# A change to a kernel

A Trainium2 kernel in raw Bass. Each change is traced through the code before it is run; then its result is given, and at the end why.

## The inputs

From the reference program:

~~~python
kernel_name = 'mk_gnn_preln_d2_gnn_r64_5bf964'
~~~

The reference program's inputs, by name, type and shape:

~~~text
x: float32 [100000, 128]
src: int32 [25000]
dst: int32 [25000]
edge_attr_128: float32 [25000, 128]
edge_weight1: float32 [25000, 1]
L0_gnn_u: float32 [1, 128]
L0_gnn_W1: float32 [256, 128]
L0_gnn_b1: float32 [128]
L0_gnn_g1: float32 [128]
L0_gnn_be1: float32 [128]
L0_gnn_W2: float32 [256, 128]
L0_gnn_b2: float32 [128]
L0_gnn_g2: float32 [128]
L0_gnn_be2: float32 [128]
L1_gnn_Wq: float32 [128, 128]
L1_gnn_bq: float32 [128]
L1_gnn_Wk: float32 [128, 128]
L1_gnn_bk: float32 [128]
L1_gnn_Wv: float32 [128, 128]
L1_gnn_bv: float32 [128]
L1_gnn_Wo: float32 [128, 128]
L1_gnn_bo: float32 [128]
~~~

## The kernel

This version passes the check below. Parts that the changes do not touch are left out, as marked.

~~~python
import concourse.bass as bass
from concourse import mybir
from contextlib import ExitStack
f32 = mybir.dt.float32
i32 = mybir.dt.int32
bf16 = mybir.dt.bfloat16
ALU = mybir.AluOpType
ACT = mybir.ActivationFunctionType
ds = bass.ds
N, E, D, H = 100000, 25000, 128, 8
HD = D // H
LN_EPS, BN_EPS, SM_EPS = 1e-5, 1e-4, 1e-16
T = 16
ROWS = 128 * T
NCH = -(-N // ROWS)
LAST = N - ROWS
DUP = (NCH * ROWS - N) // T
GR = T // 4
TP = 125
TE = 4
CE = TP * TE
ECH = E // CE
NT = E // TP
ROWE = 2 * TP
RE = E // ROWE
# ... lines 26 to 32 stand in the diff
            ahead(c + 1, (c + 1) % turn)
        behind(c, c % turn)
    turns = (chunks - 2) // turn
    ahead(0, 0)
    for c in range(turn):
        straight(c)
    with eng.Fori(1, turns) as i:
        for k in range(turn):
            ahead(turn * i + (k + 1), (k + 1) % turn)
            behind(turn * i + k, k)
    for c in range(turn * turns, chunks):
        straight(c)
def indexed(pool, chunks, waits, copy_indices, transfers):
    def straight(c):
        waits(c, c % 4)
        if c + 1 < chunks:
            copy_indices(c + 1, (c + 1) % 4)
        transfers(c, c % 4)
    turns = (chunks - 2) // 4
    copy_indices(0, 0)
    for c in range(4):
        straight(c)
    with pool.Fori(1, turns) as i:
# ... lines 56 to 59 left out
    for c in range(4 * turns, chunks):
        straight(c)
def paired(eng, chunks, step):
    step(0, 0)
    step(1, 1)
    with eng.Fori(1, chunks // 2) as i:
        for k in range(2):
            step(2 * i + k, k)
    if chunks % 2:
        step(chunks - 1, (chunks - 1) % 2)
def filled(c, s, dmas=1):
    return 8 * dmas * (c - s) + 16 * dmas
def wait_emptied(eng, sema, c, s, dmas=1):
    if not isinstance(c, int) or c >= 2:
        eng.wait_ge(sema, 8 * dmas * (c - s))
def wait_before(eng, sema, c):
    if not isinstance(c, int) or c >= 1:
        eng.wait_ge(sema, c)
def program(nc, x, src, dst, edge_attr, W1, b1, g1, be1, W2, b2, g2, be2, Wq, bq, Wk, bk, Wv, bv, Wo, bo, out):
# ... lines 79 to 84 left out
    with ctx:
        def sb(name, shape, dt=f32):
            return ctx.enter_context(nc.sbuf_tensor(name, shape, dt))[tuple(slice(None) for _ in shape)]
        def sem(name):
            return ctx.enter_context(nc.semaphore(name))
        bank = [ctx.enter_context(nc.psum_tensor(f"bank{i}", [128, 512], f32))[:, :] for i in range(8)]
# ... lines 91 to 105 left out
        mean = sb("mean", [128, NCH * T])
        rstd = sb("rstd", [128, NCH * T])
# ... lines 108 to 113 left out
        xa = [sb(f"xa{s}", [128, T, 128]) for s in range(2)]
        hn = [sb(f"hn{s}", [128, T, 130]) for s in range(2)]
        xp = [sb(f"xp{s}", [128, T, 128]) for s in range(2)]
        buf = [sb(f"buf{i}", [128, 512]) for i in range(14)]
        gram = [sb(f"gram{s}", [TP, TE, 258]) for s in range(2)]
        st = [sb(f"st{s}", [128, T, 6]) for s in range(2)]
        ln = [sb(f"ln{s}", [128, 7, T]) for s in range(2)]
        MSUM, MDIF, M2, SQ, VAR, STD, RS = range(7)
        lnm = [sb(f"lnm{s}", [128, T]) for s in range(2)]
# ... lines 123 to 126 left out
        def moments(dve, s, P, t, n, sums, squares, var, mean_out=None):
# ... lines 128 to 130 left out
            nc.vector.tensor_tensor(w[0:P, M2, 0:t], a[0:P, 0:t, 2], a[0:P, 0:t, 5], ALU.add).then_inc(sums, 1)
            dve.wait_ge(sums, n)
            nc.vector.tensor_scalar(lnm[s][0:P, 0:t], w[0:P, MSUM, 0:t], 0.5, None, ALU.mult)
            nc.vector.tensor_tensor(w[0:P, SQ, 0:t], w[0:P, MDIF, 0:t], w[0:P, MDIF, 0:t], ALU.mult).then_inc(squares, 1)
            dve.wait_ge(squares, n)
            nc.vector.scalar_tensor_tensor(w[0:P, VAR, 0:t], w[0:P, SQ, 0:t], 32.0, w[0:P, M2, 0:t],
                                           ALU.mult, ALU.add).then_inc(var, 1)
        def stddev(s, P, t):
            return nc.scalar.activation(ln[s][0:P, STD, 0:t], ln[s][0:P, VAR, 0:t], ACT.Sqrt,
                                        bias=epsc[0:P, 0:1], scale=1.0 / 128)
        load_w, load_c, load_i = sem("load_w"), sem("load_c"), sem("load_i")
        marks_set, zeroed, drawn, p_masks = sem("marks_set"), sem("zeroed"), sem("drawn"), sem("p_masks")
        v_step, t_done, c_done, rows_st = sem("v_step"), sem("t_done"), sem("c_done"), sem("rows_st")
# ... lines 144 to 151 left out
        with nc.Block() as block:
# ... lines 153 to 174 left out
            def _(pool):
# ... lines 176 to 179 left out
                nc.gpsimd.affine_select(out=ident[:, :], in_=ident[:, :], compare_op=ALU.not_equal, fill=1.0,
                                        base=0, pattern=[[-1, 128]], channel_multiplier=1).then_inc(drawn, 1)
                bv3 = blk[:, :].rearrange("p (h d) -> p h d", h=H)
                nc.gpsimd.affine_select(out=bv3, in_=bv3, compare_op=ALU.is_ge, fill=0.0,
                                        base=0, pattern=[[-HD, H], [0, HD]], channel_multiplier=1).then_inc(drawn, 1)
                pool.wait_ge(drawn, 2)
                nc.gpsimd.affine_select(out=bv3, in_=bv3, compare_op=ALU.is_ge, fill=0.0,
                                        base=HD - 1, pattern=[[HD, H], [0, HD]], channel_multiplier=-1).then_inc(drawn, 1)
                pool.wait_ge(drawn, 3)
            @block.vector
            def _(dve):
                step = [0]
                def chained(ins):
                    step[0] += 1
                    ins.then_inc(v_step, 1)
                    dve.wait_ge(v_step, step[0])
# ... lines 196 to 223 left out
                nc.vector.scalar_tensor_tensor(fl[SC], mk[NTA], SKIP, fl[DF], ALU.mult, ALU.add)
                dve.wait_ge(t_done, 1)
                chained(nc.vector.tensor_copy(row[0:1, 0:200], bank[0][0:1, 0:200]))
                nc.vector.tensor_tensor_scan(row[0:1, 201:201 + RE], row[0:1, RE:2 * RE], row[0:1, 0:RE], 0.0,
                                             ALU.mult, ALU.add).then_inc(c_done, 1)
                dve.wait_ge(t_done, 2)
                chained(nc.vector.scalar_tensor_tensor(fl[CNT], fl[PM], bank[1][0:RE, 0:1], fl[LOC], ALU.mult, ALU.add))
                chained(nc.vector.reciprocal(mk[INV], fl[CNT]))
                nc.vector.tensor_tensor(mk[TCV], mk[INV], mk[TA], ALU.mult).then_inc(p_masks, 1)
                for q, o in enumerate((srci, dsti, scai, tailc)):
                    dve.wait_ge(t_done, 3 + q)
                    for j in range(2):
                        nc.vector.tensor_copy(o[:, :].rearrange("p (r j) -> p j r", j=2)[:, j, :],
                                              bank[2 + q][0:TP, j * 128:j * 128 + RE])
                dve.wait_ge(t_done, 7)
                for q, w in enumerate((wqT, wkT, wvT, woT)):
                    last = nc.vector.tensor_copy(w[:, :], bank[6][:, q * 128:(q + 1) * 128])
                chained(last)
            @block.tensor
            def _(pe):
                pe.wait_ge(drawn, 1)
                pe.wait_ge(v_step, 3)
                nc.tensor.matmul(bank[0][0:1, 0:RE], fl[LOC][:, ROWE - 1:ROWE], ident[0:RE, 0:RE], start=True, stop=True)
                nc.tensor.matmul(bank[0][0:1, RE:2 * RE], fl[PM][:, ROWE - 1:ROWE], ident[0:RE, 0:RE],
                                 start=True, stop=True).then_inc(t_done, 1)
                pe.wait_ge(c_done, 1)
                nc.tensor.matmul(bank[1][0:RE, 0:1], row[0:1, 200:200 + RE], ones[0:1, 0:1],
                                 start=True, stop=True).then_inc(t_done, 1)
                pe.wait_ge(v_step, 4)
                for q, m in enumerate((fl[SF], fl[DF], fl[SC], mk[TA])):
                    for j in range(2):
                        last = nc.tensor.transpose(bank[2 + q][0:TP, j * 128:j * 128 + RE], m[:, j * TP:(j + 1) * TP],
                                                   ident[0:RE, 0:RE])
                    last.then_inc(t_done, 1)
                pe.wait_ge(load_w, 128)
                for q in range(4):
# ... lines 260 to 332 stand in the diff
        b_norm, b_tr, b_ht, b_u, b_put = (sem("b_" + n) for n in ("norm", "tr", "ht", "u", "put"))
        b_bns, b_step, b_col = sem("b_bns"), sem("b_step"), sem("b_col")
        def chunk(c, first=0, n=CE):
            return store[:, ds(c * SLOT + (PAD + first), n)]
        def fetches(pool, index, table, dest, free, idx_sem, load_sems):
            def waits(c, k):
                free(c, k % 2)
                pool.wait_ge(idx_sem, c + 1)
            def copy_indices(c, k):
                nc.gpsimd.tensor_copy(idx[k][:, :], index[:, ds(c * TE, TE)]).then_inc(idx_sem, 1)
            def transfers(c, k):
                for t in range(TE):
                    nc.gpsimd.indirect_dma_start(dest[k % 2][:, t, :], None, table[:, :],
                                                 bass.IndirectOffsetOnAxis(ap=idx[k][:, t:t + 1], axis=0)
                                                 ).then_inc(load_sems[k % 2], 16)
            return waits, copy_indices, transfers
        with nc.Block() as block:
            gx, ea, hT, eT = ([tiles(buf[q + s]) for s in range(2)] for q in (0, 2, 4, 6))
            hT, eT = ([buf[q + s][:, 0:CE] for s in range(2)] for q in (4, 6))
            pT, pA, pU = ([bank[q + s] for s in range(2)] for q in (0, 2, 4))
            @block.sync
            def _(sp):
                def load(c, s):
                    sp.wait_ge(b_tr, c + 1)
                    sp.dma_start(ea[s], edge_attr[ds(c * CE, CE), :].rearrange("(t p) f -> p t f", p=TP)).then_inc(b_attr[s], 16)
                paired(sp, ECH, load)
# ... lines 359 to 364 left out
            def _(dve):
                dve.sem_inc(b_norm, 2)
                def stats(c, s):
                    dve.wait_ge(b_load[s], filled(c, s, TE))
                    for t in range(TE):
                        last = nc.vector.bn_stats(st[s][0:TP, t, :], gx[s][:, t, :])
                    last.then_inc(b_cut, 1)
                    dve.wait_ge(b_cut, c + 1)
                    moments(dve, s, TP, TE, c + 1, b_sums, b_sq, b_var)
                def normalize(c, s):
                    dve.wait_ge(b_std, c + 1)
                    nc.vector.reciprocal(ln[s][0:TP, RS, 0:TE], ln[s][0:TP, STD, 0:TE]).then_inc(b_rs, 1)
                    dve.wait_ge(b_rs, c + 1)
                    for t in range(TE):
                        last = nc.vector.tensor_scalar(gx[s][:, t, :], gx[s][:, t, :], lnm[s][0:TP, t:t + 1],
                                                       ln[s][0:TP, RS, t:t + 1], ALU.subtract, ALU.mult)
                    last.then_inc(b_norm, 1)
                skewed(dve, ECH, stats, normalize)
                def sweep(c, s):
                    dve.wait_ge(b_put, c + 3)
                    nc.vector.bn_stats(bns[:, ds(c * 6, 6)], chunk(c)).then_inc(b_bns, 1)
# ... lines 386 to 395 left out
                nc.vector.tensor_tensor(bn[:, T1:T1 + 1], cols[:, BE1:BE1 + 1], bn[:, 12:13], ALU.subtract).then_inc(b_step, 1)
# ... lines 397 to 399 left out
            def _(act):
                act.sem_inc(b_ht, 2)
                act.sem_inc(b_put, 2)
                def std(c, s):
                    act.wait_ge(b_var, c + 1)
                    stddev(s, TP, TE).then_inc(b_std, 1)
                def evacuate(c, s):
# ... lines 407 to 411 left out
                    nc.scalar.activation(chunk(c), pU[s][:, 0:CE], ACT.Identity, bias=cols[:, B1:B1 + 1]).then_inc(b_put, 1)
                skewed(act, ECH, std, evacuate)
                act.wait_ge(b_col, 1)
                nc.scalar.activation(bn[:, 10:11], bn[:, 9:10], ACT.Sqrt, bias=epsc[:, 1:2]).then_inc(b_col, 1)
            @block.tensor
            def _(pe):
                pe.sem_inc(b_tr, 2)
                pe.sem_inc(b_u, 2)
                def transpose(c, s):
                    pe.wait_ge(b_norm, c + 3)
                    pe.wait_ge(b_attr[s], filled(c, s))
# ... lines 423 to 427 left out
                def project(c, s):
# ... lines 429 to 433 left out
        c_cont = [sem(f"c_cont{s}") for s in range(2)]
        c_exp, c_z = sem("c_exp"), sem("c_z")
        c_elu, c_scan = sem("c_elu"), sem("c_scan")
        def row_load(sp, row, c, to, sema):
            sp.dma_start(to, rows_d[row, ds(c * CE, CE)].partition_broadcast(128)).then_inc(sema, 16)
        with nc.Block() as block:
            cb, xe, z = ([buf[q + s][:, 0:CE] for s in range(2)] for q in (0, 2, 4))
            @block.sync
            def _(sp):
                def load(c, s):
                    sp.wait_ge(c_scan, c + 1)
                    row_load(sp, CONT, c, cb[s], c_cont[s])
                paired(sp, ECH, load)
            @block.scalar
            def _(act):
                def exp(c, s):
                    act.wait_ge(c_elu, c + 1)
                    nc.scalar.activation(xe[s], chunk(c), ACT.Exp, scale=bn[:, S1:S1 + 1], bias=bn[:, T1:T1 + 1]).then_inc(c_exp, 1)
                paired(act, ECH, exp)
            @block.vector
            def _(dve):
                dve.sem_inc(c_elu, 2)
                dve.sem_inc(c_scan, 2)
                def affine(c, s):
                    dve.wait_ge(c_scan, c + 1)
                    nc.vector.tensor_scalar(z[s], chunk(c), bn[:, S1:S1 + 1], bn[:, T1P:T1P + 1],
                                            ALU.mult, ALU.add).then_inc(c_z, 1)
                def scan(c, s):
                    dve.wait_ge(c_exp, c + 1)
                    dve.wait_ge(c_z, c + 1)
                    nc.vector.scalar_tensor_tensor(z[s], xe[s], 1.0, z[s], ALU.min, ALU.max).then_inc(c_elu, 1)
                    dve.wait_ge(c_elu, c + 3)
                    dve.wait_ge(c_cont[s], filled(c, s))
                    dve.wait_ge(c_scan, c + 2)
                    nc.vector.tensor_tensor_scan(chunk(c), cb[s], z[s], store[:, ds(c * SLOT + (PAD + CE - SLOT - 1), 1)],
                                                 ALU.mult, ALU.add).then_inc(c_scan, 1)
                skewed(dve, ECH, affine, scan)
        d_rows = [sem(f"d_rows{s}") for s in range(2)]
        d_mul, d_scan, d_put = sem("d_mul"), sem("d_scan"), sem("d_put")
        with nc.Block() as block:
            nb, tb, ts, full = ([buf[q + s][:, 0:CE] for s in range(2)] for q in (0, 2, 4, 6))
            @block.sync
            def _(sp):
                def load(c, s):
                    sp.wait_ge(d_scan, c + 1)
                    row_load(sp, NOTAIL, c * -1 + (ECH - 1), nb[s], d_rows[s])
                    row_load(sp, TC, c * -1 + (ECH - 1), tb[s], d_rows[s])
                paired(sp, ECH, load)
            @block.vector
            def _(dve):
                nc.vector.memset(full[1][:, 0:1], 0.0).then_inc(d_scan, 2)
                def scale(c, s):
                    dve.wait_ge(d_rows[s], filled(c, s, 2))
# ... lines 487 to 503 left out
        e_xd = [sem(f"e_xd{s}") for s in range(2)]
        e_idx, e_cut, e_sums, e_sq, e_var, e_std, e_rs = (sem("e_" + n) for n in ("idx", "cut", "sums", "sq", "var", "std", "rs"))
        e_norm, e_at, e_relu, e_tr, e_ht, e_y, e_put, e_agg, e_gram = (
            sem("e_" + n) for n in ("norm", "at", "relu", "tr", "ht", "y", "put", "agg", "gram"))
        gram_e = bank[6]
        with nc.Block() as block:
            gx = [tiles(buf[s]) for s in range(2)]
            hT, aT = ([buf[q + s][:, 0:CE] for s in range(2)] for q in (2, 4))
            pT, pA, pU = ([bank[q + s] for s in range(2)] for q in (0, 2, 4))
# ... lines 513 to 519 left out
            def _(sp):
                def keep(c, s):
                    sp.wait_ge(e_load[s], filled(c, s, TE))
                    sp.dma_start(xd_d[ds(c * CE, CE), :].rearrange("(t p) f -> p t f", p=TP), gx[s]).then_inc(e_xd[s], 16)
# ... lines 524 to 527 left out
            def _(dve):
                dve.sem_inc(e_norm, 2)
                dve.sem_inc(e_agg, 2)
                def stats(c, s):
                    dve.wait_ge(e_load[s], filled(c, s, TE))
                    for t in range(TE):
                        last = nc.vector.bn_stats(st[s][0:TP, t, :], gx[s][:, t, :])
                    last.then_inc(e_cut, 1)
                    dve.wait_ge(e_cut, c + 1)
                    moments(dve, s, TP, TE, c + 1, e_sums, e_sq, e_var)
                def normalize(c, s):
                    dve.wait_ge(e_std, c + 1)
                    nc.vector.reciprocal(ln[s][0:TP, RS, 0:TE], ln[s][0:TP, STD, 0:TE]).then_inc(e_rs, 1)
                    dve.wait_ge(e_rs, c + 1)
                    dve.wait_ge(e_gram, c + 1)
                    for t in range(TE):
                        last = nc.vector.tensor_scalar(gram[s][:, t, 0:128], gx[s][:, t, :], lnm[s][0:TP, t:t + 1],
                                                       ln[s][0:TP, RS, t:t + 1], ALU.subtract, ALU.mult)
                    last.then_inc(e_norm, 1)
                    dve.wait_ge(e_tr, c + 3)
                    nc.vector.tensor_tensor(gram[s][:, :, 128:256], pA[s][0:TP, :].rearrange("p (t f) -> p t f", t=TE),
                                            tailc[:, ds(c * TE, TE)].unsqueeze(2).to_broadcast([TP, TE, 128]),
                                            ALU.mult).then_inc(e_agg, 1)
                skewed(dve, ECH, stats, normalize)
            @block.scalar
            def _(act):
                for q in (e_at, e_relu, e_ht, e_put):
                    act.sem_inc(q, 2)
                def ahead(c, s):
                    act.wait_ge(e_var, c + 1)
                    stddev(s, TP, TE).then_inc(e_std, 1)
                    act.wait_ge(e_y, c + 1)
                    nc.scalar.copy(aT[s], chunk(c)).then_inc(e_at, 1)
                def behind(c, s):
                    act.wait_ge(e_tr, c + 3)
                    nc.scalar.activation(hT[s], pT[s][:, 0:CE], ACT.Relu).then_inc(e_ht, 1)
                    nc.scalar.activation(gram[s][:, :, 0:128], gram[s][:, :, 0:128], ACT.Relu).then_inc(e_relu, 1)
                    act.wait_ge(e_y, c + 3)
                    nc.scalar.copy(store[:, ds(2 * c * (SLOT // 2) + PAD, CE)], pU[s][:, 0:CE]).then_inc(e_put, 1)
                skewed(act, ECH, ahead, behind)
            @block.tensor
            def _(pe):
                for q in (e_tr, e_y, e_gram):
                    pe.sem_inc(q, 2)
# ... lines 572 to 582 left out
                def project(c, s):
# ... lines 584 to 594 left out
        f_v, f_p, f_a, f_b = sem("f_v"), sem("f_p"), sem("f_a"), sem("f_b")
# ... lines 596 to 598 left out
        sums = xa[0][:, 13, :]
        with nc.Block() as block:
            @block.vector
            def _(dve):
                step = [0]
                def chained(ins):
                    step[0] += 1
                    ins.then_inc(f_v, 1)
                    dve.wait_ge(f_v, step[0])
# ... lines 608 to 611 left out
                nc.vector.tensor_copy(sums[:, 1:2], bank[6][:, 256:257]).then_inc(f_b, 1)
                dve.wait_ge(f_p, 1)
                nc.vector.tensor_tensor(q1, bank[0][:, 0:128], w2a[:, :], ALU.mult)
                nc.vector.tensor_tensor(q2, bank[0][:, 128:256], w2b[:, :], ALU.mult).then_inc(f_b, 1)
# ... lines 616 to 619 left out
                nc.vector.tensor_tensor(bn[:, 10:11], bn[:, 9:10], bn[:, 12:13], ALU.subtract).then_inc(f_b, 1)
# ... lines 621 to 624 left out
                chained(nc.vector.scalar_tensor_tensor(bn[:, T2:T2 + 1], bn[:, 12:13], bn[:, S2:S2 + 1],
                                                       cols[:, BE2:BE2 + 1], ALU.mult, ALU.add))
                chained(nc.vector.tensor_scalar(bn[:, T2P:T2P + 1], bn[:, T2:T2 + 1], 1.0, None, ALU.add))
# ... lines 628 to 630 left out
                nc.vector.tensor_tensor(w2s[:, :], w2a[:, :], bank[2][:, 0:128], ALU.mult)
                nc.vector.tensor_copy(tB, bank[2][:, 128:256])
                chained(nc.vector.tensor_copy(hi_b, bank[2][:, 128:256]))
                chained(nc.vector.tensor_tensor(r1, tB, hi_b, ALU.subtract))
                chained(nc.vector.tensor_copy(mid_b, r1))
                chained(nc.vector.tensor_tensor(r2, r1, mid_b, ALU.subtract))
                chained(nc.vector.tensor_copy(lo_b, r2))
                for p, part in ((0, hi_b), (32, mid_b), (64, lo_b)):
                    for g in range(4):
                        last = nc.vector.tensor_copy(shift[p:p + 1, g * 128:(g + 1) * 128], part[p:p + 1, :])
                chained(last)
            @block.scalar
            def _(act):
                act.wait_ge(f_b, 3)
                nc.scalar.activation(bn[:, 14:15], bn[:, 10:11], ACT.Sqrt, bias=epsc[:, 1:2]).then_inc(f_a, 1)
            @block.tensor
            def _(pe):
                pe.wait_ge(f_b, 1)
                nc.tensor.matmul(bank[0][:, 0:128], ghh, w2a[:, :], start=True, stop=False)
                nc.tensor.matmul(bank[0][:, 0:128], gah, w2b[:, :], start=False, stop=True)
                nc.tensor.matmul(bank[0][:, 128:256], gaa, w2b[:, :], start=True, stop=True).then_inc(f_p, 1)
                nc.tensor.matmul(bank[1][:, 0:1], w2a[:, :], sums[:, 0:1], start=True, stop=False)
                nc.tensor.matmul(bank[1][:, 0:1], w2b[:, :], sums[:, 1:2], start=False, stop=True)
                pe.wait_ge(f_b, 2)
                nc.tensor.matmul(bank[1][:, 1:2], q1, ones[:, 0:1], start=True, stop=False)
                nc.tensor.matmul(bank[1][:, 1:2], q2, ones[:, 0:1], start=False, stop=True).then_inc(f_p, 1)
                pe.wait_ge(f_b, 4)
                nc.tensor.matmul(bank[2][:, 0:128], ones[:, :], dS, start=True, stop=True)
                nc.tensor.matmul(bank[2][:, 128:256], ones[:, :], dT, start=True, stop=True).then_inc(f_p, 1)
        g_load = [sem(f"g_load{s}") for s in range(2)]
# ... lines 661 to 751 stand in the diff
            def waits(c, k):
                ready(c, k % 2)
                pool.wait_ge(idx_sem, c + 1)
            def copy_indices(c, k):
                nc.gpsimd.tensor_copy(idx[k][:, :], scai[:, ds(c * TE, TE)]).then_inc(idx_sem, 1)
            def transfers(c, k):
                for t in range(TE):
                    nc.gpsimd.indirect_dma_start(out[:, :], bass.IndirectOffsetOnAxis(ap=idx[k][:, t:t + 1], axis=0),
                                                 rows[k % 2][:, t, :], None, bounds_check=N - 1, oob_is_err=False
                                                 ).then_inc(scat_sems[k % 2], 16)
            return waits, copy_indices, transfers
        with nc.Block() as block:
            xe, z = ([buf[q + s][:, 0:CE] for s in range(2)] for q in (0, 2))
            xd, x1, ob = ([tiles(buf[q + s]) for s in range(2)] for q in (4, 6, 8))
            pX = [bank[s] for s in range(2)]
            @block.sync
            def _(sp):
                def load(c, s):
                    sp.wait_ge(h_x1, c + 1)
                    sp.dma_start(xd[s], xd_d[ds(c * CE, CE), :].rearrange("(t p) f -> p t f", p=TP)).then_inc(h_xd[s], 16)
                def keep(c, s):
                    sp.wait_ge(h_x1, c + 3)
                    sp.dma_start(x1_d[ds(c * CE, CE), :].rearrange("(t p) f -> p t f", p=TP), x1[s]).then_inc(h_keep[s], 16)
                skewed(sp, ECH, load, keep)
# ... lines 776 to 778 left out
            def _(act):
                def exp(c, s):
                    act.wait_ge(h_elu, c + 1)
                    nc.scalar.activation(xe[s], chunk(c), ACT.Exp, scale=bn[:, S2:S2 + 1], bias=bn[:, T2:T2 + 1]).then_inc(h_exp, 1)
                paired(act, ECH, exp)
            @block.tensor
            def _(pe):
                pe.sem_inc(h_tr, 2)
# ... lines 787 to 794 left out
            def _(dve):
                dve.sem_inc(h_elu, 2)
                dve.sem_inc(h_x1, 2)
                def elu(c, s):
                    dve.wait_ge(h_tr, c + 1)
                    nc.vector.tensor_scalar(z[s], chunk(c), bn[:, S2:S2 + 1], bn[:, T2P:T2P + 1],
                                            ALU.mult, ALU.add).then_inc(h_z, 1)
                    dve.wait_ge(h_z, c + 1)
                    dve.wait_ge(h_exp, c + 1)
                    nc.vector.scalar_tensor_tensor(z[s], xe[s], 1.0, z[s], ALU.min, ALU.max).then_inc(h_elu, 1)
                def add(c, s):
                    dve.wait_ge(h_tr, c + 3)
                    dve.wait_ge(h_xd[s], filled(c, s))
                    wait_emptied(dve, h_keep[s], c, s)
                    nc.vector.tensor_tensor(x1[s], pX[s][0:TP, :].rearrange("p (t f) -> p t f", t=TE), xd[s], ALU.add).then_inc(h_x1, 1)
                    dve.wait_ge(h_x1, c + 3)
                    wait_emptied(dve, h_scat[s], c, s, TE)
                    nc.vector.tensor_tensor(ob[s], x1[s], bom[0:TP, :].unsqueeze(1).to_broadcast([TP, TE, 128]),
                                            ALU.add).then_inc(h_o, 1)
# ... lines 814 to 821 left out
        i_load, i_x1, i_cont, i_fin = ([sem(f"i_{n}{s}") for s in range(2)] for n in ("load", "x1", "cont", "fin"))
        i_idx, i_sub, i_cut, i_sums, i_sq, i_var, i_std, i_rs = (
            sem("i_" + n) for n in ("idx", "sub", "cut", "sums", "sq", "var", "std", "rs"))
        i_norm, i_tr, i_ht, i_q, i_qs, i_kv, i_kq, i_s, i_nb, i_max, i_diff, i_exp, i_w, i_sum, i_rec, i_attn, i_o, i_xb, i_out = (
            sem("i_" + n) for n in ("norm", "tr", "ht", "q", "qs", "kv", "kq", "s", "nb", "max", "diff", "exp", "w", "sum",
# ... lines 827 to 829 left out
        with nc.Block() as block:
# ... lines 831 to 838 left out
            ee, wv, rr, aa = (quarter(xp[1], k)[:, 0:CE] for k in range(4))
            pHs, pHt, pQ, pK, pV, pS, pO = (bank[k] for k in range(7))
            @block.sync
            def _(sp):
                def load(c, s):
                    sp.wait_ge(i_out, c + 1)
                    sp.dma_start(x1[s], x1_d[ds(c * CE, CE), :].rearrange("(t p) f -> p t f", p=TP)).then_inc(i_x1[s], 16)
                    row_load(sp, CONT, c, cb[s], i_cont[s])
                def keep(c, s):
                    sp.wait_ge(i_out, c + 3)
                    sp.dma_start(fin_d[ds(c * CE, CE), :].rearrange("(t p) f -> p t f", p=TP), fin[s]).then_inc(i_fin[s], 16)
# ... lines 850 to 853 left out
            def _(pool):
# ... lines 855 to 857 left out
                def transfers_and_bias(c, k):
                    transfers(c, k)
                    pool.wait_ge(i_x1[k % 2], filled(c, k % 2))
                    pool.wait_ge(i_out, c + 1)
                    nc.gpsimd.tensor_tensor(xb[k % 2], x1[k % 2], bom[0:TP, :].unsqueeze(1).to_broadcast([TP, TE, 128]),
                                            ALU.add).then_inc(i_xb, 1)
                indexed(pool, ECH, waits, copy_indices, transfers_and_bias)
            @block.vector
            def _(dve):
                dve.sem_inc(i_norm, 2)
                dve.sem_inc(i_out, 2)
# ... lines 869 to 874 left out
                def stats(c, s):
                    dve.wait_ge(i_load[s], filled(c, s, TE))
                    nc.vector.tensor_tensor(gx[s], gx[s], bob[0:TP, :].unsqueeze(1).to_broadcast([TP, TE, 128]),
                                            ALU.subtract).then_inc(i_sub, 1)
                    dve.wait_ge(i_x1[s], filled(c, s))
                    for t in range(TE):
                        nc.vector.bn_stats(st[s][0:TP, TE + t, :], x1[s][:, t, :])
                    dve.wait_ge(i_sub, c + 1)
                    for t in range(TE):
                        last = nc.vector.bn_stats(st[s][0:TP, t, :], gx[s][:, t, :])
                    last.then_inc(i_cut, 1)
                    dve.wait_ge(i_cut, c + 1)
                    moments(dve, s, TP, 2 * TE, c + 1, i_sums, i_sq, i_var)
                    dve.wait_ge(i_std, c + 1)
                    nc.vector.reciprocal(ln[s][0:TP, RS, 0:2 * TE], ln[s][0:TP, STD, 0:2 * TE]).then_inc(i_rs, 1)
                    dve.wait_ge(i_rs, c + 1)
                    dve.wait_ge(i_tr, c + 1)
                    for t in range(TE):
                        nc.vector.tensor_scalar(gx[s][:, t, :], gx[s][:, t, :], lnm[s][0:TP, t:t + 1],
                                                ln[s][0:TP, RS, t:t + 1], ALU.subtract, ALU.mult)
                        last = nc.vector.tensor_scalar(hd[s][:, t, :], x1[s][:, t, :], lnm[s][0:TP, TE + t:TE + t + 1],
                                                       ln[s][0:TP, RS, TE + t:TE + t + 1], ALU.subtract, ALU.mult)
                    last.then_inc(i_norm, 1)
                def attend(c, s):
                    dve.wait_ge(i_cont[s], filled(c, s))
# ... lines 900 to 903 left out
                    nc.vector.scalar_tensor_tensor(kq, pK[:, 0:CE], cols[:, BK:BK + 1], qs, ALU.add, ALU.mult).then_inc(i_kq, 1)
                    dve.wait_ge(i_s, c + 1)
                    dve.wait_ge(i_nb, c + 2)
                    nc.vector.tensor_tensor_scan(mx[s][:, 1:CE + 1], nb, pS[:, 0:CE], mx[1 - s][:, CE:CE + 1],
                                                 ALU.add, ALU.max).then_inc(i_max, 1)
# ... lines 909 to 929 left out
            def _(act):
                def std(c, s):
                    act.wait_ge(i_var, c + 1)
                    stddev(s, TP, 2 * TE).then_inc(i_std, 1)
# ... lines 934 to 944 left out
            def _(pe):
# ... lines 946 to 953 left out
                def project(c, s):
# ... lines 955 to 967 left out
        j_load, j_scat = ([sem(f"j_{n}{s}") for s in range(2)] for n in ("load", "scat"))
        j_idx = sem("j_idx")
        with nc.Block() as block:
            rows = [tiles(buf[s]) for s in range(2)]
            @block.sync
            def _(sp):
                def load(c, s):
                    wait_emptied(sp, j_scat[s], c, s, TE)
                    sp.dma_start(rows[s], fin_d[ds(c * CE, CE), :].rearrange("(t p) f -> p t f", p=TP)).then_inc(j_load[s], 16)
# ... lines 977 to 1001 left out
~~~

## The check

Each version is built for the chip and then run in the instruction-level simulator with its race detector on. The run must end, and the outputs must be finite and agree with the reference within bounds. A version can fail by a data race, a semaphore race, a deadlock, NaN or inf, wrong values, a read of memory that it has not written, or a refusal by the build. The simulator fills memory that was never written with NaN and refuses most reads of bytes that still belong to an earlier tile.

## Change 1, to the kernel above

~~~diff
--- before.py
+++ after.py
@@ -26,7 +26,30 @@
 PAD = 16
 SLOT = 512
 BIG = 1.0e30
+BL = 4
 SKIP = 131072.0
+def pipelined(eng, chunks, stages, turn=4):
+    lag = max(stage[0] for stage in stages)
+    def straight(n):
+        for l, step in stages:
+            if 0 <= n - l < chunks:
+                step(n - l, (n - l) % turn)
+    first, last = -(-(lag + turn) // turn), (chunks - 1) // turn
+    for n in range(first * turn):
+        straight(n)
+    with eng.Fori(first - 1, last - 1) as i:
+        for k in range(turn):
+            for l, step in stages:
+                step(turn * i + (turn + k - l), (k - l) % turn)
+    for n in range(last * turn, chunks + lag):
+        straight(n)
+def nth(c, back=0):
+    return c + (5 - back)
+def loaded(c, k, dmas=1):
+    return 4 * dmas * (c - k) + 16 * dmas
+def wait_stored(eng, sema, c, k, dmas=1):
+    if not isinstance(c, int) or c >= 4:
+        eng.wait_ge(sema, 4 * dmas * (c - k))
 def skewed(eng, chunks, ahead, behind, turn=2):
     def straight(c):
         if c + 1 < chunks:
@@ -260,73 +283,88 @@
                     last = nc.tensor.transpose(bank[6][:, q * 128:(q + 1) * 128], wraw[q], ident[:, :])
                 last.then_inc(t_done, 1)
         gram_h = bank[7]
-        a_load = [sem(f"a_load{s}") for s in range(2)]
-        a_cut, a_sums, a_sq, a_var, a_std, a_rs = (sem("a_" + n) for n in ("cut", "sums", "sq", "var", "std", "rs"))
+        xin = [xa[0], xa[1], xp[0], xp[1]]
+        AT = 10
+        a_load = [sem(f"a_load{k}") for k in range(4)]
+        a_cut, a_sums, a_sq, a_var, a_std, a_rs, a_nm = (sem("a_" + n) for n in ("cut", "sums", "sq", "var", "std", "rs", "nm"))
         a_norm, a_relu, a_gram, a_kept = (sem("a_" + n) for n in ("norm", "relu", "gram", "kept"))
         def base(c):
             return LAST if isinstance(c, int) and c == NCH - 1 else c * ROWS
         with nc.Block() as block:
             @block.sync
             def _(sp):
-                def load(c, s):
-                    sp.wait_ge(a_norm, c + 1)
-                    sp.dma_start(xa[s][:, :, :],
-                                 x[ds(base(c), ROWS), :].rearrange("(p j) f -> p j f", j=T)).then_inc(a_load[s], 16)
-                paired(sp, NCH, load)
+                def load(c, k):
+                    sp.wait_ge(a_norm, nth(c, 4))
+                    sp.wait_ge(a_relu, nth(c, 4))
+                    sp.dma_start(xin[k][:, :, :],
+                                 x[ds(base(c), ROWS), :].rearrange("(p j) f -> p j f", j=T)).then_inc(a_load[k], 16)
+                pipelined(sp, NCH, [(0, load)])
             @block.vector
             def _(dve):
-                dve.sem_inc(a_norm, 2)
-                def stats(c, s):
-                    dve.wait_ge(a_load[s], filled(c, s))
+                dve.sem_inc(a_norm, 4)
+                def stats(c, k):
+                    s = k % 2
+                    dve.wait_ge(a_load[k], loaded(c, k))
                     for j in range(T):
-                        last = nc.vector.bn_stats(st[s][:, j, :], xa[s][:, j, :])
+                        last = nc.vector.bn_stats(st[s][:, j, :], xin[k][:, j, :])
                     last.then_inc(a_cut, 1)
                     dve.wait_ge(a_cut, c + 1)
-                    dve.wait_ge(a_kept, c + 1)
+                    dve.wait_ge(a_kept, nth(c, 2))
+                    dve.wait_ge(a_relu, nth(c, 2))
                     moments(dve, s, 128, T, c + 1, a_sums, a_sq, a_var)
-                def normalize(c, s):
+                def normalize(c, k):
+                    s = k % 2
                     dve.wait_ge(a_std, c + 1)
                     nc.vector.reciprocal(ln[s][:, RS, :], ln[s][:, STD, :]).then_inc(a_rs, 1)
                     dve.wait_ge(a_rs, c + 1)
-                    dve.wait_ge(a_gram, c + 1)
-                    for j in range(T):
-                        last = nc.vector.tensor_scalar(hn[s][:, j, 0:128], xa[s][:, j, :], lnm[s][:, j:j + 1],
+                    nc.vector.scalar_tensor_tensor(ln[s][:, SQ, 0:AT], lnm[s][:, 0:AT], -1.0, ln[s][:, RS, 0:AT],
+                                                   ALU.mult, ALU.mult).then_inc(a_nm, 1)
+                    dve.wait_ge(a_gram, nth(c, 2))
+                    for j in range(AT, T):
+                        last = nc.vector.tensor_scalar(hn[s][:, j, 0:128], xin[k][:, j, :], lnm[s][:, j:j + 1],
                                                        ln[s][:, RS, j:j + 1], ALU.subtract, ALU.mult)
                     last.then_inc(a_norm, 1)
-                skewed(dve, NCH, stats, normalize)
+                pipelined(dve, NCH, [(0, stats), (1, normalize)])
             @block.gpsimd
             def _(pool):
-                pool.sem_inc(a_kept, 2)
-                def keep(c, s):
+                pool.sem_inc(a_kept, 4)
+                def keep(c, k):
                     pool.wait_ge(a_rs, c + 1)
-                    nc.gpsimd.tensor_copy(mean[:, ds(c * T, T)], lnm[s][:, :])
-                    nc.gpsimd.tensor_copy(rstd[:, ds(c * T, T)], ln[s][:, RS, :]).then_inc(a_kept, 1)
-                paired(pool, NCH, keep)
+                    nc.gpsimd.tensor_copy(mean[:, ds(c * T, T)], lnm[k % 2][:, :])
+                    nc.gpsimd.tensor_copy(rstd[:, ds(c * T, T)], ln[k % 2][:, RS, :]).then_inc(a_kept, 1)
+                pipelined(pool, NCH, [(0, keep)])
             @block.scalar
             def _(act):
-                def std(c, s):
+                act.sem_inc(a_relu, 4)
+                def std(c, k):
                     act.wait_ge(a_var, c + 1)
-                    stddev(s, 128, T).then_inc(a_std, 1)
-                def relu(c, s):
-                    act.wait_ge(a_norm, c + 3)
-                    nc.scalar.activation(hn[s][:, :, 0:128], hn[s][:, :, 0:128], ACT.Relu).then_inc(a_relu, 1)
+                    stddev(k % 2, 128, T).then_inc(a_std, 1)
+                def relu(c, k):
+                    s = k % 2
+                    act.wait_ge(a_nm, c + 1)
+                    act.wait_ge(a_gram, nth(c, 2))
+                    for j in range(AT):
+                        nc.scalar.activation(hn[s][:, j, 0:128], xin[k][:, j, :], ACT.Relu,
+                                             scale=ln[s][:, RS, j:j + 1], bias=ln[s][:, SQ, j:j + 1])
+                    act.wait_ge(a_norm, nth(c))
+                    nc.scalar.activation(hn[s][:, AT:T, 0:128], hn[s][:, AT:T, 0:128], ACT.Relu).then_inc(a_relu, 1)
                     if isinstance(c, int) and c == NCH - 1:
-                        act.wait_ge(a_relu, c + 1)
+                        act.wait_ge(a_relu, nth(c))
                         nc.scalar.activation(hn[s][0:DUP, :, 0:129], hn[s][0:DUP, :, 0:129], ACT.Relu,
                                              scale=-1.0).then_inc(a_relu, 1)
-                skewed(act, NCH, std, relu)
+                pipelined(act, NCH, [(0, std), (1, relu)])
             @block.tensor
             def _(pe):
-                pe.sem_inc(a_gram, 2)
+                pe.sem_inc(a_gram, 4)
                 nc.tensor.matmul(gram_h[:, 0:129], zrow[0:1, 0:128], zrow[0:1, 0:129], start=True, stop=False)
-                def products(c, s):
-                    last_chunk = isinstance(c, int) and c == NCH - 1
-                    pe.wait_ge(a_relu, c + (2 if last_chunk else 1))
+                def products(c, k):
+                    s, last_chunk = k % 2, isinstance(c, int) and c == NCH - 1
+                    pe.wait_ge(a_relu, nth(c, -1 if last_chunk else 0))
                     for j in range(T):
                         last = nc.tensor.matmul(gram_h[:, 0:129], hn[s][:, j, 0:128], hn[s][:, j, 0:129], start=False,
                                                 stop=last_chunk and j == T - 1)
                     last.then_inc(a_gram, 1)
-                paired(pe, NCH, products)
+                pipelined(pe, NCH, [(0, products)])
         b_load = [sem(f"b_load{s}") for s in range(2)]
         b_attr = [sem(f"b_attr{s}") for s in range(2)]
         b_idx, b_cut, b_sums, b_sq, b_var, b_std, b_rs = (sem("b_" + n) for n in ("idx", "cut", "sums", "sq", "var", "std", "rs"))
@@ -661,91 +699,98 @@
         g_store = [sem(f"g_store{s}") for s in range(2)]
         g_norm, g_xp, g_tr, g_ht, g_y, g_exp, g_elu, g_sum = (
             sem("g_" + n) for n in ("norm", "xp", "tr", "ht", "y", "exp", "elu", "sum"))
+        def group(n, back=0):
+            return n + (9 - back)
         with nc.Block() as block:
-            hT, xe, wv = ([buf[q + s] for s in range(2)] for q in (0, 2, 4))
-            pT, pY = ([bank[q + s] for s in range(2)] for q in (0, 2))
+            hT, xe = ([buf[q + b] for b in range(4)] for q in (0, 4))
+            wv = [buf[8 + b] for b in range(2)]
+            pT, pY = ([bank[q + b] for b in range(4)] for q in (0, 4))
             @block.sync
             def _(sp):
-                def load(c, s):
-                    sp.wait_ge(g_norm, GR * c + GR)
-                    sp.wait_ge(g_xp, GR * c + GR)
+                def load(c, k):
+                    s = k % 2
+                    sp.wait_ge(g_norm, GR * c + (GR + 4))
+                    sp.wait_ge(g_xp, GR * c + (GR + 4))
                     sp.dma_start(xa[s][:, :, :],
                                  x[ds(base(c), ROWS), :].rearrange("(p j) f -> p j f", j=T)).then_inc(g_load[s], 16)
-                def keep(c, s):
-                    sp.wait_ge(g_sum, GR * c + GR)
+                def keep(c, k):
+                    s = k % 2
+                    sp.wait_ge(g_sum, GR * c + (GR + 8))
                     first = DUP if isinstance(c, int) and c == NCH - 1 else 0
                     sp.dma_start(out[ds(base(c) + first * T, ROWS - first * T), :].rearrange("(p j) f -> p j f", j=T),
                                  xp[s][first:128, :, :]).then_inc(g_store[s], 16)
-                skewed(sp, NCH, load, keep)
+                pipelined(sp, NCH, [(0, load), (2, keep)], turn=2)
                 for s in range(2):
                     sp.wait_ge(g_store[s], 16 * ((NCH + 1 - s) // 2))
             @block.gpsimd
             def _(pool):
-                pool.sem_inc(g_xp, 2 * GR)
+                pool.sem_inc(g_xp, 8)
                 def add_bias(c, s):
                     pool.wait_ge(g_load[s], filled(c, s))
                     wait_emptied(pool, g_store[s], c, s)
                     nc.gpsimd.tensor_tensor(xp[s][:, :, :], xa[s][:, :, :],
                                             bom[:, :].unsqueeze(1).to_broadcast([128, T, 128]), ALU.add).then_inc(g_xp, GR)
-                paired(pool, NCH, add_bias)
+                pipelined(pool, NCH, [(0, add_bias)], turn=2)
             @block.vector
             def _(dve):
-                dve.sem_inc(g_norm, 2 * GR)
-                dve.sem_inc(g_elu, 2)
-                def normalize(c, s):
-                    dve.wait_ge(g_load[s], filled(c, s))
-                    dve.wait_ge(g_tr, GR * c + GR)
-                    for j in range(T):
-                        last = nc.vector.tensor_scalar(hn[s][:, j, 0:128], xa[s][:, j, :], mean[:, ds(c * T + j, 1)],
-                                                       rstd[:, ds(c * T + j, 1)], ALU.subtract, ALU.mult)
-                        if j % 4 == 3:
-                            last.then_inc(g_norm, 1)
-                def combine(c, s):
-                    dve.wait_ge(g_xp, GR * c + 3 * GR)
-                    for g in range(GR):
-                        n, b = GR * c + g, g % 2
-                        dve.wait_ge(g_exp, n + 3)
-                        nc.vector.scalar_tensor_tensor(wv[b][:, :], xe[b][:, :], 1.0, pY[b][:, :], ALU.min, ALU.max).then_inc(g_elu, 1)
-                        dve.wait_ge(g_elu, n + 3)
-                        o = xp[s][:, g * 4:(g + 1) * 4, :].rearrange("p t f -> p (t f)")
-                        nc.vector.tensor_tensor(o, wv[b][:, :], o, ALU.add).then_inc(g_sum, 1)
-                skewed(dve, NCH, normalize, combine)
+                for q in (g_norm, g_elu, g_sum):
+                    dve.sem_inc(q, 8)
+                def normalize(n, k):
+                    s, g = k // GR, k % GR
+                    dve.wait_ge(g_load[s], 2 * (n - k) + 16)
+                    dve.wait_ge(g_tr, group(n, 8))
+                    for j in range(4 * g, 4 * g + 4):
+                        last = nc.vector.tensor_scalar(hn[s][:, j, 0:128], xa[s][:, j, :], mean[:, ds(4 * n + (j - 4 * g), 1)],
+                                                       rstd[:, ds(4 * n + (j - 4 * g), 1)], ALU.subtract, ALU.mult)
+                    last.then_inc(g_norm, 1)
+                def combine(n, k):
+                    s, g, b = k // GR, k % GR, k % 4
+                    dve.wait_ge(g_exp, group(n))
+                    dve.wait_ge(g_sum, group(n, 2))
+                    nc.vector.scalar_tensor_tensor(wv[k % 2][:, :], xe[b][:, :], 1.0, pY[b][:, :], ALU.min, ALU.max).then_inc(g_elu, 1)
+                def add(n, k):
+                    s, g = k // GR, k % GR
+                    dve.wait_ge(g_elu, group(n))
+                    dve.wait_ge(g_xp, group(n + (GR - 1 - g)))
+                    o = xp[s][:, g * 4:(g + 1) * 4, :].rearrange("p t f -> p (t f)")
+                    nc.vector.tensor_tensor(o, wv[k % 2][:, :], o, ALU.add).then_inc(g_sum, 1)
+                pipelined(dve, NCH * GR, [(0, normalize), (BL, combine), (BL + 1, add)], turn=2 * GR)
             @block.scalar
             def _(act):
                 for q in (g_ht, g_exp):
-                    act.sem_inc(q, 2)
+                    act.sem_inc(q, 8)
                 def relu(n, k):
-                    b = k % 2
-                    act.wait_ge(g_tr, n + 2 * GR + 1)
-                    act.wait_ge(g_y, n + 1)
+                    b = k % 4
+                    act.wait_ge(g_tr, group(n))
+                    act.wait_ge(g_y, group(n, 4))
                     nc.scalar.activation(hT[b][:, :], pT[b][:, :], ACT.Relu).then_inc(g_ht, 1)
                 def exp(n, k):
-                    b = k % 2
-                    act.wait_ge(g_y, n + 3)
-                    act.wait_ge(g_elu, n + 1)
+                    b = k % 4
+                    act.wait_ge(g_y, group(n))
+                    act.wait_ge(g_elu, group(n, 4))
                     nc.scalar.activation(xe[b][:, :], pY[b][:, :], ACT.Exp, bias=epsc[:, 2:3]).then_inc(g_exp, 1)
-                skewed(act, NCH * GR, relu, exp, turn=2 * GR)
+                pipelined(act, NCH * GR, [(0, relu), (2, exp)], turn=2 * GR)
             @block.tensor
             def _(pe):
-                pe.sem_inc(g_tr, 2 * GR)
-                pe.sem_inc(g_y, 2)
+                for q in (g_tr, g_y):
+                    pe.sem_inc(q, 8)
                 def transpose(n, k):
-                    b, s, g = k % 2, k // GR % 2, k % GR
-                    pe.wait_ge(g_norm, n + 2 * GR + 1)
-                    pe.wait_ge(g_ht, n + 1)
+                    b, s, g = k % 4, k // GR, k % GR
+                    pe.wait_ge(g_norm, group(n))
+                    pe.wait_ge(g_ht, group(n, 4))
                     for t in range(4):
                         last = nc.tensor.transpose(pT[b][:, t * 128:(t + 1) * 128], hn[s][:, 4 * g + t, 0:128], ident[:, :])
                     last.then_inc(g_tr, 1)
                 def project(n, k):
-                    b = k % 2
-                    pe.wait_ge(g_elu, n + 1)
+                    b = k % 4
+                    pe.wait_ge(g_elu, group(n, 4))
                     nc.tensor.matmul(pY[b][:, :], ones_b[:, :], shift[:, :], start=True, stop=False)
-                    pe.wait_ge(g_ht, n + 3)
+                    pe.wait_ge(g_ht, group(n))
                     for t in range(4):
                         last = nc.tensor.matmul(pY[b][:, t * 128:(t + 1) * 128], hT[b][:, t * 128:(t + 1) * 128], w2s[:, :],
                                                 start=False, stop=t == 3)
                     last.then_inc(g_y, 1)
-                skewed(pe, NCH * GR, transpose, project, turn=2 * GR)
+                pipelined(pe, NCH * GR, [(0, transpose), (2, project)], turn=2 * GR)
         h_xd, h_keep, h_scat = ([sem(f"h_{n}{s}") for s in range(2)] for n in ("xd", "keep", "scat"))
         h_exp, h_z, h_elu, h_tr, h_x1, h_o, h_idx = (sem("h_" + n) for n in ("exp", "z", "elu", "tr", "x1", "o", "idx"))
         def puts(pool, rows, ready, idx_sem, scat_sems):
~~~

### Trace

1. The hunks, in order.
   - Constants and helpers: adds `BL = 4`, `pipelined`, `nth`, `loaded` and `wait_stored` (not used in the printed lines).
   - Phase A: input ring of four (`xin` = `xa[0], xa[1], xp[0], xp[1]`), four `a_load` semaphores, new `a_nm`. Columns 0:10 of the normalisation move from VectorE to ScalarE through `ln[s][:, SQ, 0:AT]`. Start counts become 4.
   - Phase G: four `hT` (`buf[0..3]`), four `xe` (`buf[4..7]`), two `wv` (`buf[8..9]`), `pT` in banks 0-3, `pY` in banks 4-7. Start counts become 8. Normalise, combine and add run per group.

2. Loop arithmetic. `N` = 100000 and `ROWS` = 2048 give `NCH` = 49, `LAST` = 97952, `DUP` = 22. With lag 0 and turn 4, first = 1 and last = 12: straight 0..3, `Fori(0, 11)` gives n = 4..47, tail 48. With lag 1, first = 2: straight 0..7, loop 8..47, tail 48..49. With turn 2 and lag 2: straight 0..3, loop 4..47, tail 48..50. With 196 groups, turn 8 and lag 5: first = 2, last = 24, so straight 0..15, loop 16..191, tail 192..200. No chunk is skipped or doubled. Chunk 48 is always a Python int, so `base(48)` is `LAST` and the `NCH - 1` tests fire.

3. Phase A counts. A semaphore starting at 4 reads c+5 once chunk c is done, so `nth(c)` means chunk c, `nth(c, 2)` chunk c-2, and `nth(c, 4)` chunk c-4. Waits for negative chunks ask at most 4, which the owner's `sem_inc(…, 4)` meets. `loaded(c, k)` gives 16 for c = k, 32 for c = k+4, and 192+16 = 208 for c = 48, k = 0: 13 loads of slot 0. These agree.

4. Can a load overwrite an input still being read? ScalarE now reads `xin[k]` in relu, VectorE in stats and normalize. The load waits `sp.wait_ge(a_norm, nth(c, 4))` and `sp.wait_ge(a_relu, nth(c, 4))`. The `a_relu` increment sits on the last activation, after the ten that read `xin`; the Trainium skill's PSUM page states ScalarE's queue is strict FIFO. The stats reads were completed through `a_cut`. Both readers are covered. `xp` first serves as an input here; earlier uses lie in a previous Block, and lines 91 to 105 are left out. Every load precedes its reads through `a_load`.

5. The new affine. `scalar_tensor_tensor(ln[s][:, SQ, 0:AT], lnm…, -1.0, RS…, mult, mult)` makes -mean·rstd. It follows `dve.wait_ge(a_rs, c + 1)`, so RS has landed; `lnm` landed before the `squares` wait. ScalarE computes Relu(x·rstd − mean·rstd), equal to the old form apart from rounding. The `[128,1]` scale and bias operands are a legal ACTIVATE form on the skill's ScalarE page. `act.wait_ge(a_nm, c + 1)` carries RS, SQ and, through VectorE's `a_load` wait, the input.

6. Does SQ get overwritten while ScalarE reads it? `moments` for c+2 rewrites SQ of the same s. Stats holds `dve.wait_ge(a_relu, nth(c, 2))` before `moments`; for c = 2 that is 5, relu of chunk 0. RS is rewritten by normalize(c+2), later still on VectorE. The earlier read of SQ by the VAR op finished before `a_var`, which std and then `a_std` follow. `lnm` and RS read by GpSimd are held by `a_kept` at c+3, keep of c-2. Closed on every reader.

7. `hn` slots. Both writers wait `a_gram` at `nth(c, 2)`, products of the same slot. The in-place Relu on `AT:T` waits `a_norm`, `nth(c)`. Products wait `a_relu`, `nth(c)`. Last chunk: the Relu brings `a_relu` to 4+49 = 53, `wait_ge(a_relu, 53)` passes, the `DUP` activation makes 54, and products wait `nth(48, -1)` = 54. Exact.

8. Cycle in phase A? VectorE step n runs stats(n), then normalize(n-1); ScalarE runs std(n), then relu(n-1). stats(2) needs relu(0), behind std(1), which needs stats(1): VectorE step 1, ahead. relu(0) needs normalize(0), also VectorE step 1. normalize(2) needs products(0), which needs only relu(0). No cycle.

9. Phase G, sync engine. With start 8, `g_norm` ≥ 4c+8 means all groups through 4c-1, that is chunk c-1 rather than c-2. That is tighter than a two-slot ring needs; does it lock? `g_xp` ≥ 4c+8 also asks for add_bias(c-1), which needs the store of c-3. The queue runs load(n), keep(n-2), so keep(c-3) sits before load(c). keep(c-3) waits `4(c-3)+12`: add of group 4c-9, VectorE step 4c-4, whose normalize needs load(c-1), already issued ahead. Groups to 4c-1 need no load(c), and their interleaved adds reach only group 4c-6 of chunk c-2. So load(c) always becomes free. Trips: c = 0 asks 8; c = 1 asks 12 after chunk 0. The last keep asks 4·48+12 = 204 = 8+196.

10. Normalise indices. k = n mod 8, `s, g = k // 4, k % 4`. The load wait `2*(n-k)+16` at n = 13, k = 5 is 32: second load of slot 1, chunk 3. Mean column `4*n + (j-4g)` at n = 13, j = 4 gives 52 = 3·16+4. The `hn` reuse waits `group(n, 8)`: transpose of n-8, the same place.

11. PSUM and scratch rings. transpose(n) writes bank n%4 after relu(n-4); project(n) writes bank 4+n%4 after combine(n-4), which itself waited exp(n-4). exp(n) and combine(n) read one `pY` bank, but combine waits `g_exp`, `group(n)`, so they never overlap. relu rewrites `hT[b]` after `g_y` n-4; exp rewrites `xe[b]` after `g_elu` n-4. Combine rewrites `wv[k % 2]` after `g_sum` n-2. Do banks 6 and 7 still hold the grams? Phase f, the Block before, takes them, and each `pY` opens with `start=True` over all 512 columns, clearing stale bits on that bank.

12. Add and `xp`. `g_xp` at `group(n + 3 - g)` is 4c+12, add_bias of chunk c. Add waits `g_elu`, `group(n)`, for its own combine. The store waits all four adds, and pool waits `g_store` before rewriting. Rewriting `xa` two chunks on is inside the tighter waits.

13. Group cycle. At PE step n, project(n-2) needs combine(n-6), VectorE step n-2. VectorE step n's combine(n-4) needs exp(n-4), ScalarE step n-2, whose relu(n-2) needs normalize(n-2). project(n-4) needs combine(n-8), VectorE step n-4. All point backwards.

14. Whether `shift`, `w2s` or another live value sits in `buf[6..9]` is in lines left out. `shift` pairs with `ones_b` as a bf16 operand while `buf` is f32; nothing printed places live data there. No SBUF is added, and three more semaphores keep the visible count near 150 of the 256 on the core, of which some are reserved.

15. Weighing. The riskiest new access is ScalarE reading `xin`, RS and SQ outside VectorE's own order; the two `a_relu` waits, in load and stats, close it. The tightened load wait costs overlap but makes no cycle. The forecast is a pass, the remaining doubt being aliases in the omitted lines.

Verdict before the run: it passes the check (chance of passing: 88 in 100).

### Result

The version passed the check.

## Why change 1 passed

A near version deadlocked:

~~~text
DeadlockException: Deadlock detected!
simulate(): machine quiescent with 5 timeline(s) still parked — deadlock:
  Core 0: DVE waits for SP, SP waits for DVE.
  The program has branches, so an instruction said to be still to come may never run.
  Core 0: DVE is stuck at I-3395 (EventSemaphore, just before kernel.py:743): g_load0 (Sem180) is 16 and must be >= 32. SP I-3215 (DMACopy, kernel.py:714) would add 16, but comes 2 instructions after I-3212, where SP is stuck; 2 more instructions would add to it.
[cut]
~~~

From that version to this one:

~~~diff
--- before.py
+++ after.py
@@ -720,5 +720,5 @@
                     sp.dma_start(out[ds(base(c) + first * T, ROWS - first * T), :].rearrange("(p j) f -> p j f", j=T),
                                  xp[s][first:128, :, :]).then_inc(g_store[s], 16)
-                pipelined(sp, NCH, [(0, load), (1, keep)], turn=2)
+                pipelined(sp, NCH, [(0, load), (2, keep)], turn=2)
                 for s in range(2):
                     sp.wait_ge(g_store[s], 16 * ((NCH + 1 - s) // 2))
~~~

The tightest place is the sync queue of the out-stage. `add` trails `normalize` by `BL + 1` = 5 groups, more than a chunk of `GR` = 4. VectorE step 8 therefore runs `normalize` of group 8 before `add` of group 3.

Group 8 opens chunk 2 and waits for `g_load[0]` at `2 * (n - k) + 16` = 32, which only load 2 brings. The store of chunk 0 waits for `g_sum` at 12, while adds 0 to 2 leave it at 11.

The line `pipelined(sp, NCH, [(0, load), (2, keep)], turn=2)` issues load 2 ahead of keep 0. Load 2 waits for `g_norm` and `g_xp` at 16, which chunks 0 and 1 meet. In general keep c-3 precedes load c and needs the add of group 4c-9, in VectorE step 4c-4, whose normalize needs only load c-1.

With `(1, keep)` keep 0 stood ahead of load 2. The message agrees: `g_load0` "is 16 and must be >= 32", and the SP copy that would add 16 comes 2 instructions after the one where SP is stuck. That stuck wait is likely keep 0's `g_sum`; the message does not name it. The rule, that an engine's later instructions stay behind a blocked wait, comes from the message and the code. Elsewhere, `a_relu` waits in `load` and `stats` cover ScalarE's new reads.

The trace in hindsight. Step 9 decided it: keep c-3 stands before load c, and the add it waits for, group 4c-9, sits in VectorE step 4c-4, needing only load c-1. That is the order the near version broke, though the step did not try the shorter lag. Step 15 ranked ScalarE's phase A reads as riskier; the near run points to the sync queue instead.

The recounted numbers hold; Step 14 rested on left-out lines for where `shift` and `w2s` live, and its semaphore total was an estimate. Step 4 left earlier uses of `xp` to unprinted lines, and step 11 the reading of `gram_h`. The pass settles these doubts for the simulator only; a chip was not run.

To carry over. When a consumer is made to trail its producer by more than one chunk on the same engine, check that the in-order load/store queue issues every load the producer needs before the store that waits for the trailing consumer.
